# A change to a kernel

A Trainium2 kernel in raw Bass. Each change is traced through the code before it is run; then its result is given, and at the end why.

## The inputs

From the reference program:

~~~python
kernel_name = 'mk_metaformer_d2_conv_nchw128_r4_e8d652'
~~~

The reference program's inputs, by name, type and shape:

~~~text
x: float32 [8, 32, 64, 64]
L0_conv_w1_real: float32 [32, 32, 32, 32]
L0_conv_w1_imag: float32 [32, 32, 32, 32]
L0_conv_w2_real: float32 [32, 32, 32, 32]
L0_conv_w2_imag: float32 [32, 32, 32, 32]
L0_ffn_gate_w: float32 [16, 32]
L0_ffn_gate_b: float32 [16]
L0_ffn_weight1: float32 [16, 33, 128]
L0_ffn_weight2: float32 [16, 129, 32]
L1_conv_w_d: float32 [32, 32, 9]
L1_conv_b_d: float32 [32]
L1_conv_w_u: float32 [32, 32, 9]
L1_conv_b_u: float32 [32]
L1_conv_w_r: float32 [32, 32, 9]
L1_conv_b_r: float32 [32]
L1_conv_w_l: float32 [32, 32, 9]
L1_conv_b_l: float32 [32]
L1_ffn_gate_w: float32 [16, 32]
L1_ffn_gate_b: float32 [16]
L1_ffn_weight1: float32 [16, 33, 128]
L1_ffn_weight2: float32 [16, 129, 32]
~~~

## The kernel

This version passes the check below. Parts that the changes do not touch are left out, as marked.

~~~python
from contextlib import ExitStack
import numpy as np
import concourse.bass as bass
from concourse import mybir
B, C, H, W = 8, 32, 64, 64
P = 128
BL, BH = P // C, B * C // P
TOK = H * W
KY = W // 2
NE, NHID = 16, 128
Q = 4
HO = H // Q
TAPS = 9
NT = TOK // P
BANK = 512
NW = 4
WRUN = W // NW
HB, MO = B // 2, P // 2
KYC = 4
NCH = KY // KYC
X8 = H // 2 // Q
WCOLS = 2 * X8 * KYC * 2 * C
NF = BH * TOK
LN_C_EPS, LN_T_EPS = (1e-6, 1e-6), 1e-5
MASKED = -3.0e38
F32 = mybir.dt.float32
BF16 = mybir.dt.bfloat16
ALU = mybir.AluOpType
ACT = mybir.ActivationFunctionType
AX_X = mybir.AxisListType.X
def build_kernel(nc, x_in, dft, wspec, conv_w, conv_b, gate_w, gate_b, w1, w2, b2, own, out):
    with ExitStack() as ctx:
        def sb(name, shape, dt=F32):
            return ctx.enter_context(nc.sbuf_tensor(name, shape, dt))
        def sem(name):
            return ctx.enter_context(nc.semaphore(name))
        RA, RB, RCD = sb("RA", [P, NF]), sb("RB", [P, NF]), sb("RCD", [P, 2 * NF])
        RC, RD = RCD[:, 0:NF], RCD[:, NF:2 * NF]
        RE = sb("RE", [P, 3 * WCOLS])
        PS = ctx.enter_context(nc.psum_tensor("PS", [P, 8, BANK], F32))
        dft_sb = sb("dft_sb", [P, 6, P])
        centre, ident, fwd_w, fwd_h, inv_h, inv_w = (dft_sb[:, i, :] for i in range(6))
        own_sb = sb("own_sb", [P, B])
        conv_sb = sb("conv_sb", [P, 4, 3, P])
        convb_sb, negb_sb = sb("convb_sb", [P, 4]), sb("negb_sb", [P, 4])
        gate_sb = sb("gate_sb", [P, 2, BL * NE])
        proj = sb("proj", [P, 2, P + BL * NE])
        gateb_sb = sb("gateb_sb", [P, 2])
        w1_sb = sb("w1_sb", [C + 1, NE, NHID])
        w2_sb, b2_sb = sb("w2_sb", [P, 2, NE, C]), sb("b2_sb", [C, 2, NE])
        eps_sb = sb("eps_sb", [P, 2])
        sums, std, rstd = sb("sums", [P, 256]), sb("std", [P, 256]), sb("rstd", [P, 256])
        cand, top8 = sb("cand", [P, 4 * 8]), sb("top8", [P, 8])
        negmax, expsum, rsum = sb("negmax", [P, 1]), sb("expsum", [P, 1]), sb("rsum", [P, 1])
        ones = sb("ones", [1, C])
        rs_row, rs_rep = sb("rs_row", [1, P]), sb("rs_rep", [C, P])
        pooled = sb("pooled", [C + 1, B, NE])
        hid = sb("hid", [P, NE, B])
        eout = sb("eout", [C, B, NE])
        espread = sb("espread", [P, B, C])
        warm = sb("warm", [P, P], BF16)
        s_x = [sem(f"x_loaded{i}") for i in range(8)]
        s_dft, s_par = sem("dft_loaded"), sem("params_loaded")
# ... lines 64 to 67 left out
        s_gp, s_gpc = sem("gate_projected"), sem("gate_copied")
# ... lines 69 to 85 left out
        s_rt, s_rr = sem("rsum_turned"), sem("rsum_row_copied")
        s_rb, s_rp = sem("rsum_spread"), sem("rsum_rep_copied")
        s_pl, s_pc = sem("pooled_full"), sem("pooled_copied")
        s_h, s_g = sem("hidden_full"), sem("gelu_done")
        s_o, s_ob = sem("experts_full"), sem("experts_biased")
        s_ot, s_os = sem("experts_turned"), sem("experts_spread")
        s_sc, s_ad = sem("scatter_full"), sem("scatter_added")
        s_ff, s_fd = sem("follower_full"), sem("follower_drained")
        s_st, s_cv = sem("state_ready"), sem("conv_ready")
        s_row, s_arc, s_pad = sem("row_fetched"), sem("row_archived"), sem("state_zeroed")
        s_ph = [sem(f"columns_in{j}") for j in range(Q)]
        s_php = [sem(f"columns_in_pool{j}") for j in range(Q)]
        s_co = [sem(f"conv_out{i}") for i in range(NW)]
        s_cop = sem("conv_out_pool")
        s_x3, s_x3d, s_out = sem("conv_added_pool"), sem("conv_added_dve"), sem("stored")
        N_SET, N_PAR = 5, 7
        def blk(region, n):
            return region[:, n * P:(n + 1) * P]
        def banks(b0, nb):
            return PS[:, b0:b0 + nb, :].rearrange("p k c -> p (k c)")
        XB = RB[:, :].rearrange("p (s x z r q b) -> p s x z r q b", s=2, x=X8, z=2 * KYC, r=2, q=Q)
        Z = RCD[:, :].rearrange("p (c x w n) -> p c x w n", c=NCH, x=X8, w=2)
        V = RA[:, :].rearrange("p (c x a r n) -> p c x a r n", c=NCH, x=X8, a=2, r=2)
        V_of_b = RA[:, :].rearrange("p (c m b) -> p c m b", c=NCH, b=B)
        WR = RE[:, :].rearrange("p (s a x y n) -> p s a x y n", s=3, a=2, x=X8, y=KYC)
        imtmp = RE[:, 0:2 * 1024].rearrange("p (s n) -> p s n", s=2)
        square = RE[:, 2 * WCOLS:3 * WCOLS].rearrange("p (s n) -> p s n", s=2)
        LT = RD[:, 0:TOK].rearrange("p (t h n) -> p t h n", h=BH, t=NT)
        L = (RB[:, 0:TOK], RC[:, 0:TOK])
        L2, E = RD[:, 0:TOK], RD[:, TOK:2 * TOK]
        WTOK = RE[:, 0:WCOLS].rearrange("p (t n) -> p t n", t=NT)
        XW = RD.rearrange("p (i b o v) -> p i b o v", i=Q, b=B, o=HO)
        XV = RE[:, 0:NF].rearrange("p (j b o v) -> p j b o v", j=Q, b=B, o=HO)
        XF = RB[:, :].rearrange("p (v j b o) -> p (v j) b o", v=HO, j=Q, b=B)
        CO = RD.rearrange("p (k i w t o) -> p k i w t o", k=NW, i=Q, w=WRUN, t=BH)
        X3 = RA[:, :].rearrange("p (k t i w o) -> p k t i w o", k=NW, t=BH, i=Q, w=WRUN)
        state = RE[:, 2 * WCOLS + 3072:2 * WCOLS + 3072 + 4 * B * (HO + 2)].rearrange(
            "p (s b v) -> p s b v", s=4, b=B)
        rowb = RE[:, NF:NF + 4 * P].rearrange("p (s b v) -> p s b v", s=4, b=B)
        def by_run(ap, k):
            return ap.rearrange("p (o i w) -> p i w o", o=HO, i=Q)[:, :, W - WRUN * (k + 1):W - WRUN * k, :]
        G_T1 = 0
        G_LT = (8, 12)
        LN0, EX0 = (0, 16), (8, 24)
        POOL_GROUPS = (1, 3, 5)
        LNS, EXS = (0, 13), (8, 21)
        def slot(j):
            return banks(2 * (j % 4), 2)
        def wait_drained(eng, j):
            eng.wait_ge(s_da, j // 2 + 1)
            if j >= 1:
                eng.wait_ge(s_dd, (j + 1) // 2)
        def wait_one_drained(eng, j):
            eng.wait_ge(s_dd if j % 2 else s_da, j // 2 + 1)
        def turn_slot(g):
            return banks(2 * (g % 2), 2)
        def dft_slot(g):
            return banks(4 + 2 * (g % 2), 2)
        def f1_pairs(g, i):
            o = RC.rearrange("p (t k r h) -> p t h r k", t=BH, k=KY, r=2)[:, g // 4, 16 * (g % 4):16 * (g % 4) + 16]
            return [(o, i.rearrange("p (h r k) -> p h r k", r=2, k=KY))]
        def t1_pairs(j):
            g = j - G_T1
            return [(RA[:, 1024 * g:1024 * g + 1024], slot(j))]
        def xb_pairs(c, first):
            pairs = []
            for bl in (first, first + 1):
# ... lines 153 to 158 left out
        def z_bank(c, k):
            return RCD[:, 2048 * c + BANK * k:2048 * c + BANK * (k + 1)]
        def t2_pairs(c):
            pairs = []
            for bh in range(BH):
                o = RB[:, :].rearrange("p (t k b o) -> p t b k o", t=BH, k=KY, b=BL)[:, bh, :, KYC * c:KYC * c + KYC]
                i = turn_slot(c)[:, BANK * bh:BANK * (bh + 1)].rearrange("p (b y o) -> p b y o", b=BL, y=KYC)
                pairs.append((o, i))
            return pairs
        def if2_pairs(g):
            o = RD.rearrange("p (t h r k) -> p t k r h", t=BH, h=H, r=2)[:, g % 2, 8 * (g // 2):8 * (g // 2) + 8]
            return [(o, dft_slot(g).rearrange("p (k r h) -> p k r h", k=8, r=2))]
        def t3_pairs(g):
            return [(RB[:, 1024 * g:1024 * g + 1024], turn_slot(g))]
        def xw_pairs(g, i):
            i = i.rearrange("p (b o i v) -> p i b o v", b=BL, o=4, i=Q)
            return [(XW[:, k, :, 4 * (g % 4):4 * (g % 4) + 4, :].rearrange("p (b t) o v -> p t b o v", t=BH)[:, g // 4],
                     i[:, k]) for k in range(Q)]
        FED = (5, 9)
        def ln_slot(g):
            return banks(2 * (g % 4), 2)
        def lt_pair(l, j):
            g = j - G_LT[l]
            if l == 0:
                return L[0][:, 1024 * g:1024 * g + 1024], slot(j)
            return by_run(L[1], g), slot(j).rearrange("p (i w o) -> p i w o", i=Q, w=WRUN)
        def part(x, l, g):
            if l == 0:
                return x[:, 1024 * g:1024 * g + 1024]
            return x.rearrange("p (h w) -> p h w", w=W)[:, :, W - WRUN * (g + 1):W - WRUN * g]
        CW = (E, RC[:, TOK:2 * TOK])
        def centred(l, g):
            return RB[:, 1024 * (7 - g):1024 * (8 - g)] if l else RA[:, 1024 * g:1024 * g + 1024]
        def row_count(s, t):
            return 127 * (s // 2) + 63 * (s % 2) + t + 1
        def half_count(s, t, h):
            return 2 * row_count(s, t) - 1 + h
        def state_slot(s, u):
            return (u + 3 * (s % 2)) % 4
        def conv_bank(u, h):
            return PS[:, 2 * h + u % 2, 0:HB * HO].rearrange("p (b v) -> p b v", b=HB)
        def row_at(image, s, q, u):
            if s % 2:
                q, u = HO - 1 - q, Q - 1 - u
            if image is XF:
                return XF[:, bass.ds(Q * q + u, 1)].rearrange("p a b o -> p (a b) o")
            qs = bass.ds(q, 1)
            if image is XW:
                return XW[:, u, :, qs, :].rearrange("p b o v -> p b (o v)")
            return XV[:, u, :, :, qs].rearrange("p b o v -> p b (o v)")
        SRC, DST = (XW, XW, XV, XF), (XW, XW, XF, XF)
        MOVED = (5, 5, 4, 2)
        def on_pool(n, m):
            return m == 3 or (m == 2 and n % 2 == 0)
        def wait_columns(eng, j):
            share = sum(on_pool(j, i) for i in range(Q))
            eng.wait_ge(s_ph[j], 16 * (Q * len(MOVED) - share))
            eng.wait_ge(s_php[j], 16 * share)
        def move_rows(eng, n, mine, sems):
            o1 = HO - sum(MOVED[:n])
            o0 = o1 - MOVED[n]
            eng.wait_ge(s_arc, 63 + 63 - Q * o0)
            for j in range(Q):
                for i in range(Q):
                    if mine(j, i):
                        eng.dma_start(XV[C * i:C * i + C, j, :, o0:o1, :],
                                      XW[C * j:C * j + C, i, :, o0:o1, :]).then_inc(sems[j], 16)
        def move_columns(eng, v0, v1, mine, done):
            k = NW - 1 - v0 // (HO // NW)
            w0 = Q * v0 % WRUN
            eng.wait_ge(s_arc, 3 * 63 + 63 - Q * v0)
            for i in range(Q):
                for bl in range(BL):
                    if mine(i, bl):
                        eng.dma_start(CO[C * bl:C * bl + C, k, i, w0:w0 + Q * (v1 - v0)],
                                      XF[C * i:C * i + C, Q * v0:Q * v1, BH * bl:BH * bl + BH, :]
                                      ).then_inc(done, 16)
        def add_conv(eng, k, bh, done):
            eng.tensor_tensor(X3[:, k, bh], CO[:, k, :, :, bh], by_run(RC[:, TOK * bh:TOK * (bh + 1)], k),
                              ALU.add).then_inc(done, 1)
        block = ctx.enter_context(nc.Block())
        @block.sync
        def _(sp):
            for g in range(8):
                sp.dma_start(RA[:, 1024 * g:1024 * g + 1024], x_in[:, 1024 * g:1024 * g + 1024]).then_inc(s_x[g], 16)
            for c in range(2):
                sp.dma_start(RE[:, WCOLS * c:WCOLS * (c + 1)], wspec[c]).then_inc(s_wc[c], 16)
            for o, i in ((conv_sb, conv_w), (convb_sb, conv_b), (gate_sb, gate_w), (gateb_sb, gate_b),
                         (w2_sb, w2), (b2_sb, b2), (own_sb, own)):
                sp.dma_start(o[:], i).then_inc(s_par, 16)
            sp.dma_start(w1_sb[:], w1[0]).then_inc(s_w1[0], 16)
            for c in range(2, NCH):
                if c == 2:
                    sp.wait_ge(s_sum, 8)
                else:
                    sp.wait_ge(s_mix, 4 * (c - 2))
                sp.dma_start(RE[:, WCOLS * (c % 3):WCOLS * (c % 3 + 1)], wspec[c]).then_inc(s_wc[c % 3], 16)
            sp.wait_ge(s_t0, NCH)
            sp.wait_ge(s_t1, NCH)
            sp.dma_start(RC, x_in).then_inc(s_xr, 16)
            sp.wait_ge(s_h, 1)
            sp.dma_start(w1_sb[:], w1[1]).then_inc(s_w1[1], 16)
            for n in range(len(MOVED)):
                move_rows(sp, n, lambda j, i: n < len(MOVED) - 1 or not on_pool(j, i), s_ph)
            for k in range(3):
                move_columns(sp, 12 - 4 * k, 16 - 4 * k, lambda i, bl: True, s_co[k])
            move_columns(sp, 2, 4, lambda i, bl: True, s_co[3])
            move_columns(sp, 0, 2, lambda i, bl: not on_pool(i, bl), s_co[3])
            for i in range(2 * NW):
                halves = out.rearrange("p (k t a n) -> p k a t n", k=NW, t=BH, a=2)
                done = RA[:, :].rearrange("p (k t a n) -> p k a t n", k=NW, t=BH, a=2)
                sp.wait_ge(s_ad, 16 + 2 * (i + 1))
                sp.dma_start(halves[:, i // 2, i % 2], done[:, i // 2, i % 2]).then_inc(s_out, 16)
            sp.wait_ge(s_out, 16 * 2 * NW)
        @block.gpsimd
        def _(pool):
            pool.memset(RB[:, :], 0.0).then_inc(s_zero, 1)
            def squares(l):
                for g in POOL_GROUPS:
                    pool.wait_ge(s_xc, 8 * l + g + 1)
                    pool.wait_ge(s_sum, EX0[l] + g - 1)
                    xc = centred(l, g)
                    pool.tensor_tensor(square[:, 1, 0:1024], xc, xc, ALU.mult).then_inc(s_sqp, 1)
            squares(0)
            pool.memset(state, 0.0).then_inc(s_pad, 1)
            move_rows(pool, len(MOVED) - 1, on_pool, s_php)
            for k in range(NW - 1):
                pool.wait_ge(s_co[k], 16 * Q * BL)
                for bh in range(BH):
                    add_conv(pool, k, bh, s_x3)
            move_columns(pool, 0, 2, on_pool, s_cop)
            squares(1)
        @block.tensor
        def _(pe):
            def group(j, ins, rhs):
                for n, lhs in enumerate(ins):
                    if rhs is None:
                        m = pe.transpose(blk(slot(j), n), lhs, ident)
                    else:
                        m = pe.matmul(blk(slot(j), n), lhs, rhs, start=True, stop=True)
                m.then_inc(s_full, 1)
            def centre_group(ln, g):
                if ln == 0:
                    pe.wait_ge(s_x[g], 16)
                else:
                    pe.wait_ge(s_ad, 2 * g + 2 if g < 2 else 16)
                if g >= 4:
                    pe.wait_ge(s_fd, 8 * ln + g - 3)
                for n in range(8):
                    if ln == 0:
# ... lines 309 to 314 left out
            def norm_tokens(ln, follow):
                def follower(g):
                    pe.wait_ge(s_nrm, 8 * ln + g + 1)
                    follow(g).then_inc(s_ff, 1)
                if ln == 1:
                    follower(0)
                for g in range(2 * ln, 4):
                    centre_group(ln, g)
                for g in range(ln, 8):
                    follower(g)
                    if 1 <= g < 5:
                        centre_group(ln, g + 3)
            def keep_warm(bank, n):
                for _ in range(n):
                    pe.matmul(PS[:, bank, 0:P], warm[:, :], warm[:, :], start=True, stop=True)
# ... lines 330 to 332 left out
            def dft_w(g):
                for n in range(8):
                    m = pe.matmul(blk(ln_slot(g), n), blk(RD, 8 * g + n), fwd_w, start=True, stop=True)
                return m
            norm_tokens(0, dft_w)
            pe.wait_ge(s_fd, 8)
            pe.wait_ge(s_par, 16 * N_PAR)
            for l in range(2):
                m = pe.matmul(PS[:, 6 + l, 0:BL * NE], centre, gate_sb[:, l, :], start=True, stop=True)
            m.then_inc(s_gp, 1)
            for g in range(8):
                if g == 3:
                    pe.wait_ge(s_gpc, 1)
                if g >= 4:
                    wait_one_drained(pe, G_T1 + g - 4)
# ... lines 348 to 361 left out
            def mix(c):
# ... lines 363 to 365 left out
                for k in range(4):
                    if c >= 1:
                        pe.wait_ge(s_md if k < 2 else s_ma, 2 * (c - 1) + k % 2 + 1)
                    for n in range(8):
                        x, y = divmod(8 * k + n, KYC)
# ... lines 371 to 383 left out
            for c in range(NCH):
                if c == 0:
                    pe.wait_ge(s_xbd, NCH)
                    pe.wait_ge(s_xba, NCH)
                pe.wait_ge(s_md, 2 * NCH if c else 2)
                pe.wait_ge(s_ma, 2 * NCH if c else 2)
                for w, full, read in ((1, s_t1, s_tmp), (0, s_t0, s_comb)):
                    if c >= 2:
# ... lines 392 to 396 left out
            def turn(g, ins):
                for n, lhs in enumerate(ins):
                    m = pe.transpose(blk(turn_slot(g), n), lhs, ident)
                m.then_inc(s_tf, 1)
            def turn_spectrum(c):
                pe.wait_ge(s_comb, max(c + 1, NCH - 1))
                if c >= 2:
                    pe.wait_ge(s_td, c - 1)
                turn(c, [V_of_b[:, c, :, b] for b in range(B)])
            def dft_h(g):
                pe.wait_ge(s_td, 2 * (g // 2) + 2)
                if g >= 2:
                    pe.wait_ge(s_dr, g - 1)
                for n in range(8):
                    m = pe.matmul(blk(dft_slot(g), n), blk(RB, KY * (g % 2) + 8 * (g // 2) + n), inv_h,
                                  start=True, stop=True)
                m.then_inc(s_df, 1)
# ... lines 414 to 422 left out
            def turn_image(g):
                if g == 0:
                    pe.wait_ge(s_dr, 7)
                if g == 4:
                    pe.wait_ge(s_dr, 8)
                pe.wait_ge(s_td, 8 + max(g - 1, 0))
                turn(g, [blk(RD, 8 * g + n) for n in range(8)])
            def dft_w_back(g):
                pe.wait_ge(s_td, 8 + g + 1)
                if g < 2:
                    pe.wait_ge(s_dr, 7 + g)
                else:
                    pe.wait_ge(s_res, g - 1)
                for n in range(8):
                    m = pe.matmul(blk(dft_slot(g), n), blk(RB, 8 * g + n), inv_w, start=True, stop=True)
                m.then_inc(s_if1, 1)
            turn_image(0)
            turn_image(1)
            for g in range(8):
                dft_w_back(g)
                if g + 2 < 8:
                    turn_image(g + 2)
            def experts(l):
                if l == 0:
                    pe.wait_ge(s_gpc, 3)
                    pe.wait_ge(s_res, 6)
                    keep_warm(0, 16)
                    pe.wait_ge(s_res, 8)
                if l == 1:
                    pe.wait_ge(s_st, half_count(3, H - 1, 1))
                for g in range(8):
                    if l == 1:
                        if g < 6:
                            pe.wait_ge(s_x3, 2 * (g // 2) + 2)
                        else:
                            pe.wait_ge(s_x3d, g - 5)
                    if g >= 2:
                        pe.wait_ge(s_xc, 8 * l + g - 1)
                    for n in range(8):
                        t, bh = 8 * (g // 2) + n, g % 2
                        src = blk(RC, bh * NT + t) if l == 0 else blk(RA, 8 * g + n)
                        m = pe.matmul(PS[:, 4 * (g % 2) + n // 2, 192 * (n % 2):192 * (n % 2) + 192], src,
                                      proj[:, l, :], start=True, stop=True)
                    m.then_inc(s_pr, 1)
                for g in range(4):
# ... lines 468 to 473 left out
                pe.wait_ge(s_rs, l + 1)
                pe.transpose(PS[0:1, 6, 0:P], rsum[:, :], ident).then_inc(s_rt, 1)
                def pool_tokens(g):
                    pe.wait_ge(s_wtd, 4 * l + g + 1)
# ... lines 478 to 486 left out
                for g in range(4):
                    pe.wait_ge(s_ord if l else s_msk, g + 1)
                    if g >= 2:
                        pe.wait_ge(s_wtd, 4 * l + g - 1)
# ... lines 491 to 495 left out
                    if g == 1:
                        pe.wait_ge(s_rr, l + 1)
                        pe.matmul(PS[0:C, 7, 0:P], ones[:, :], rs_row[:, :], start=True, stop=True).then_inc(s_rb, 1)
                    if g >= 1:
                        pool_tokens(g - 1)
# ... lines 501 to 521 left out
                for k in range(16):
                    if k >= 4:
                        pe.wait_ge(s_ad, 16 * l + k - 3)
                    if l == 0:
                        bh, ch = divmod(k, 8)
                    else:
                        ch, bh = divmod(k, 2)
                    rhs = CW[l][:, ch * BANK:(ch + 1) * BANK]
                    pe.matmul(PS[:, 4 + k % 4, :], espread[:, BL * bh:BL * bh + BL, :].rearrange("p b o -> p (b o)"), rhs,
                              start=True, stop=True).then_inc(s_sc, 1)
                    if l == 0 and k in FED:
                        centre_group(1, FED.index(k))
            experts(0)
            def turn_rows(g):
                for n in range(8):
                    bl, hb = divmod(n, 2)
                    m = pe.transpose(blk(ln_slot(g), n), blk(RA, 8 * g + BL * hb + bl), ident)
                return m
            norm_tokens(1, turn_rows)
            pe.wait_ge(s_fd, 16)
            pe.wait_ge(s_pad, 1)
            for s in range(4):
                def step(q, u):
                    for h in range(2):
                        pe.wait_ge(s_st, half_count(s, Q * q + u - 1, h))
                        for d in range(3):
                            prev = state[:, state_slot(s, u - 1), HB * h:HB * (h + 1), d:d + HO]
                            for o in range(2):
                                m = pe.matmul(conv_bank(u, h)[MO * o:MO * (o + 1)],
                                              conv_sb[:, s, d, MO * o:MO * (o + 1)], prev,
                                              start=(d == 0), stop=(d == 2))
                        m.then_inc(s_cv, 1)
                for u in range(1, Q):
                    step(0, u)
                with pe.Fori(1, HO) as q:
                    for u in range(Q):
                        step(q, u)
            experts(1)
        @block.scalar
        def _(act):
            act.dma_start(dft_sb[:], dft).then_inc(s_dft, 16)
            def root(n, first, width, eps):
                act.wait_ge(s_sum, n + 1)
                act.activation(std[:, first:first + width], sums[:, first:first + width], ACT.Sqrt, bias=eps,
                               scale=1.0 / C).then_inc(s_std, 1)
            def norm_tokens(ln, pairs):
                def drain_follower(g):
                    act.wait_ge(s_ff, 8 * ln + g + 1)
                    for o, i in pairs(g, ln_slot(g)):
                        m = act.copy(o, i)
                    m.then_inc(s_fd, 1)
                for g in range(8):
                    if g == 4 - 2 * ln:
                        drain_follower(0)
                    if g >= 4:
                        drain_follower(g - 3)
                    act.wait_ge(s_cen, 8 * ln + g + 1)
                    if LN0[ln] + g >= 2:
                        act.wait_ge(s_sum, LN0[ln] + g - 1)
                    act.activation(square[:, g % 2, 0:1024], ln_slot(g), ACT.Square).then_inc(s_sq, 1)
                    if ln == 1 and g < 2:
                        root(LN0[1] + g, 32 * g, 32, eps_sb[:, 0:1])
                    elif g >= 1 + 2 * ln:
                        root(LN0[ln] + g - 1, 32 * (g - 1), 32, eps_sb[:, 0:1])
                root(LN0[ln] + 7, 224, 32, eps_sb[:, 0:1])
                for g in range(5, 8):
                    drain_follower(g)
            def drain(j, pairs):
                act.wait_ge(s_full, j + 1)
                for o, i in pairs(j):
                    m = act.copy(o, i)
                m.then_inc(s_da, 1)
# ... lines 594 to 607 left out
            for c in range(NCH):
                if c + 1 < NCH:
                    spread(c + 1)
                for k in (2, 3):
                    act.wait_ge(s_mix, 4 * c + k + 1)
                    act.copy(z_bank(c, k), PS[:, 4 + k, :]).then_inc(s_ma, 1)
            for c in range(NCH):
                act.wait_ge(s_t1, c + 1)
                if c >= 2:
                    act.wait_ge(s_comb, c - 1)
                act.copy(imtmp[:, c % 2, :], banks(4 * (c % 2) + 2, 2)).then_inc(s_tmp, 1)
            for first, pairs in ((0, t2_pairs), (8, t3_pairs)):
                for g in range(8):
                    act.wait_ge(s_tf, first + g + 1)
                    for o, i in pairs(g):
                        m = act.copy(o, i)
                    m.then_inc(s_td, 1)
            def experts(l):
                for g in range(8):
                    act.wait_ge(s_pr, 8 * l + g + 1)
                    xc = PS[:, 4 * (g % 2):4 * (g % 2) + 4, 0:384].rearrange("p k (j n) -> p k j n", j=2)[:, :, :, 0:P]
                    t0, bh = 8 * (g // 2), g % 2
                    raw = PS[:, 4 * (g % 2):4 * (g % 2) + 4, 0:384].rearrange("p k (j n) -> p k j n", j=2)[:, :, :, P:]
                    act.copy(LT[:, t0:t0 + 8, bh, :].rearrange("p (k j) n -> p k j n", j=2), raw)
                    if g not in POOL_GROUPS:
                        act.wait_ge(s_sum, EX0[l] + g - 1)
                        act.activation(square[:, g % 2, 0:1024].rearrange("p (k j n) -> p k j n", k=4, j=2), xc,
                                       ACT.Square).then_inc(s_sq, 1)
                    act.copy(centred(l, g).rearrange("p (k j n) -> p k j n", k=4, j=2), xc).then_inc(s_xc, 1)
                    if g >= 1:
                        root(EX0[l] + g - 1, 32 * (g - 1), 32, eps_sb[:, 1:2])
                root(EX0[l] + 7, 224, 32, eps_sb[:, 1:2])
                for j in range(G_LT[l], G_LT[l] + 4):
                    act.wait_ge(s_full, j + 1)
                    o, i = lt_pair(l, j)
                    act.activation(o, i, ACT.Identity, bias=gateb_sb[:, l:l + 1]).then_inc(s_ld, 1)
                act.wait_ge(s_nm, l + 1)
                act.activation(E, L[l], ACT.Exp, bias=negmax[:, :], accum_out=expsum[:, :]).then_inc(s_exp, 1)
                if l == 1:
                    for k in range(NW):
                        act.wait_ge(s_msk, 4 + k + 1)
                        act.copy(CW[1][:, 1024 * k:1024 * k + 1024].rearrange("p (i w o) -> p i w o", i=Q, w=WRUN),
                                 by_run(E, k)).then_inc(s_ord, 1)
                act.wait_ge(s_rt, l + 1)
                act.copy(rs_row[:, :], PS[0:1, 6, 0:P]).then_inc(s_rr, 1)
                act.wait_ge(s_rb, l + 1)
                act.copy(rs_rep[:, :], PS[0:C, 7, 0:P]).then_inc(s_rp, 1)
                act.wait_ge(s_h, l + 1)
                act.activation(hid[:, :, :].rearrange("p e b -> p (e b)"), PS[:, 6, 0:P], ACT.Gelu).then_inc(s_g, 1)
            act.wait_ge(s_par, 16 * N_PAR)
            experts(0)
            norm_tokens(1, xw_pairs)
            for s in range(4):
                def fetch(s, q, u):
                    act.activation(rowb[:, u], row_at(SRC[s], s, q, u), ACT.Identity,
                                   bias=convb_sb[:, s:s + 1]).then_inc(s_row, 1)
                def archive(q, u):
                    act.copy(row_at(DST[s], s, q, u), state[:, state_slot(s, u), :, 1:1 + HO]).then_inc(s_arc, 1)
                def step(q, u):
                    act.wait_ge(s_st, half_count(s, Q * q + u, 1))
                    fetch(s, q + (u + 2) // Q, (u + 2) % Q)
                    archive(q, u)
                def last(u):
                    act.wait_ge(s_st, half_count(s, H - Q + u, 1))
                    archive(HO - 1, u)
                if s == 0:
                    act.wait_ge(s_fd, 16)
                    fetch(s, 0, 1)
                    fetch(s, 0, 2)
                elif s == 2:
                    wait_columns(act, 0)
                    act.copy(XF[:, 0], XV[:, 0, :, :, 0])
                    for u in (1, 2):
                        wait_columns(act, u)
                        fetch(s, 0, u)
                    wait_columns(act, 3)
                for u in range(1, Q):
                    step(0, u)
                with act.Fori(1, HO - 1) as q:
                    for u in range(Q):
                        step(q, u)
                step(HO - 1, 0)
                step(HO - 1, 1)
                last(2)
                if s % 2 == 0:
                    act.wait_ge(s_arc, 63 * s + 62)
                    fetch(s + 1, 0, 1)
                last(3)
                if s % 2 == 0:
                    fetch(s + 1, 0, 2)
            experts(1)
        @block.vector
        def _(dve):
            dve.memset(eps_sb[:, 0:1], LN_C_EPS[0]).then_inc(s_set, 1)
            dve.memset(eps_sb[:, 1:2], LN_T_EPS).then_inc(s_set, 1)
            dve.memset(ones[:, :], 1.0).then_inc(s_set, 1)
            dve.memset(pooled[C:C + 1, :, :], 1.0).then_inc(s_set, 1)
            dve.memset(warm[:, :], 0.0).then_inc(s_set, 1)
            def norm_tokens(ln):
                def total(g):
                    dve.wait_ge(s_sq, LNS[ln] + g + 1)
                    dve.tensor_reduce(sums[:, 32 * g:32 * g + 32],
                                      square[:, g % 2, 0:1024].rearrange("p (a c) -> p a c", c=C), AX_X,
                                      ALU.add).then_inc(s_sum, 1)
                def norm(g):
                    r = rstd[:, 32 * g:32 * g + 32]
                    dve.wait_ge(s_std, LN0[ln] + g + 1)
                    dve.reciprocal(r, std[:, 32 * g:32 * g + 32]).then_inc(s_rec, 1)
                    dve.wait_ge(s_rec, LN0[ln] + g + 1)
                    if ln == 0:
                        m = dve.tensor_tensor(RD[:, 1024 * g:1024 * g + 1024].rearrange("p (a c) -> p a c", c=C),
                                              ln_slot(g).rearrange("p (a c) -> p a c", c=C),
                                              r.unsqueeze(2).to_broadcast([P, 32, C]), ALU.mult)
                    else:
                        for hb in range(2):
                            k = slice(BANK * hb, BANK * (hb + 1))
                            m = dve.tensor_tensor(
                                RA[:, 1024 * g:1024 * g + 1024][:, k].rearrange("p (b j c) -> p j b c", b=BL, j=Q),
                                ln_slot(g)[:, k].rearrange("p (j b c) -> p j b c", b=BL, j=Q),
                                r[:, 16 * hb:16 * hb + 16].rearrange("p (j b) -> p j b", b=BL).unsqueeze(3)
                                .to_broadcast([P, Q, BL, C]), ALU.mult)
                    m.then_inc(s_nrm, 1)
                def add_experts(first, last):
                    for k in range(first, last):
                        x2 = RC[:, BANK * k:BANK * (k + 1)]
                        dve.wait_ge(s_sc, k + 1)
                        dve.tensor_tensor(x2, PS[:, 4 + k % 4, :], x2, ALU.add).then_inc(s_ad, 1)
                if ln == 0:
                    total(0)
                    total(1)
                    norm(0)
                    total(2)
                    norm(1)
                    total(3)
                    norm(2)
                else:
                    add_experts(0, FED[0] + 1)
                    total(0)
                    add_experts(FED[0] + 1, FED[1] + 1)
                    norm(0)
                    total(1)
                    add_experts(FED[1] + 1, 16)
                    norm(1)
                    total(2)
                    total(3)
                    norm(2)
                for g in range(3, 8):
                    if g < 7:
                        total(g + 1)
                    norm(g)
            def drain(j, pairs):
                dve.wait_ge(s_full, j + 1)
                for o, i in pairs(j):
                    m = dve.tensor_copy(o, i)
                m.then_inc(s_dd, 1)
            norm_tokens(0)
            dve.wait_ge(s_gp, 1)
            dve.tensor_copy(proj[:, :, P:], PS[:, 6:8, 0:BL * NE]).then_inc(s_gpc, 1)
            for j in range(G_T1 + 1, G_T1 + 8, 2):
                drain(j, t1_pairs)
# ... lines 768 to 774 left out
                    m = dve.tensor_copy(o, i)
                m.then_inc(s_xbd, 1)
            spread(0)
            for c in range(NCH):
                if c + 1 < NCH:
                    spread(c + 1)
                for k in (0, 1):
                    dve.wait_ge(s_mix, 4 * c + k + 1)
                    dve.tensor_copy(z_bank(c, k), PS[:, 4 + k, :]).then_inc(s_md, 1)
            dve.tensor_scalar(negb_sb[:, :], convb_sb[:, :], -1.0, None, ALU.mult).then_inc(s_gpc, 1)
            dve.tensor_copy(proj[:, :, 0:P], centre.unsqueeze(1).to_broadcast([P, 2, P])).then_inc(s_gpc, 1)
            for c in range(NCH):
                dve.wait_ge(s_t0, c + 1)
                dve.wait_ge(s_tmp, c + 1)
                by_re = banks(4 * (c % 2), 2).rearrange("p (x a r n) -> p x a r n", x=X8, a=2, r=2)
                by_im = imtmp[:, c % 2, :].rearrange("p (x a r n) -> p x a r n", x=X8, a=2, r=2)
                dve.tensor_tensor(V[:, c, :, :, 0, :], by_re[:, :, :, 0, :], by_im[:, :, :, 1, :], ALU.subtract)
                dve.tensor_tensor(V[:, c, :, :, 1, :], by_re[:, :, :, 1, :], by_im[:, :, :, 0, :],
                                  ALU.add).then_inc(s_comb, 1)
# ... lines 794 to 803 left out
            def experts(l):
                def total(g):
                    if g in POOL_GROUPS:
                        dve.wait_ge(s_sqp, 3 * l + g // 2 + 1)
                    else:
                        dve.wait_ge(s_sq, EXS[l] + (g + 1) // 2 + 1)
                    dve.tensor_reduce(sums[:, 32 * g:32 * g + 32],
                                      square[:, g % 2, 0:1024].rearrange("p (a c) -> p a c", c=C), AX_X,
                                      ALU.add).then_inc(s_sum, 1)
                def scale(g):
# ... lines 814 to 819 left out
                    lt = LT[:, t0:t0 + 8, bh, :].rearrange("p t (b e) -> p t b e", e=NE)
                    dve.tensor_tensor(lt, lt, r.unsqueeze(3).to_broadcast([P, 8, BL, NE]), ALU.mult).then_inc(s_lg, 1)
                total(0)
                if l == 1:
# ... lines 824 to 838 left out
                dve.wait_ge(s_mx, l + 1)
                dve.tensor_scalar(negmax[:, :], top8[:, 0:1], -1.0, None, ALU.mult).then_inc(s_nm, 1)
                dve.match_replace(L2, top8[:, :], L[l], MASKED).then_inc(s_rep, 1)
                dve.wait_ge(s_exp, l + 1)
                dve.reciprocal(rsum[:, :], expsum[:, :]).then_inc(s_rs, 1)
                dve.wait_ge(s_rep, l + 1)
                def mask(g):
                    left, chosen = (part(x, l, g) for x in (L2, E))
                    dve.scalar_tensor_tensor(out=chosen, in0=left, scalar=MASKED / 2, in1=chosen,
                                             op0=ALU.is_le, op1=ALU.mult).then_inc(s_msk, 1)
                def weigh(g):
                    dve.wait_ge(s_wt, 4 * l + g + 1)
                    dve.tensor_tensor(WTOK[:, 8 * g:8 * g + 8, :].rearrange("p t (b e) -> p (t b) e", e=NE),
                                      banks(2 * (g % 2), 2).rearrange("p (a e) -> p a e", e=NE),
                                      rstd[:, 64 * g:64 * g + 64].unsqueeze(2).to_broadcast([P, 64, NE]),
                                      ALU.mult).then_inc(s_wtd, 1)
                mask(0)
                mask(1)
# ... lines 857 to 875 left out
                dve.tensor_tensor(eout[:, :, :].rearrange("p b e -> p e b"),
                                  PS[0:C, 7, 0:P].rearrange("p (e b) -> p e b", b=B),
                                  b2_sb[:, l, :].unsqueeze(2).to_broadcast([C, NE, B]), ALU.add).then_inc(s_ob, 1)
                dve.wait_ge(s_ot, l + 1)
                dve.scalar_tensor_tensor(out=espread[:, :, :],
                                         in0=PS[:, 4, 0:C].unsqueeze(1).to_broadcast([P, B, C]),
                                         scalar=rsum[:, :], in1=own_sb[:, :].unsqueeze(2).to_broadcast([P, B, C]),
                                         op0=ALU.mult, op1=ALU.mult).then_inc(s_os, 1)
                if l == 1:
                    for k in range(16):
                        dve.wait_ge(s_sc, 16 + k + 1)
                        run, half, bh = k // 4, k // 2 % 2, k % 2
                        x4 = RA[:, 2048 * run + 1024 * bh + BANK * half:2048 * run + 1024 * bh + BANK * (half + 1)]
                        dve.tensor_tensor(x4, PS[:, 4 + k % 4, :], x4, ALU.add).then_inc(s_ad, 1)
            experts(0)
            norm_tokens(1)
            for s in range(4):
                if s % 2 == 0:
                    if s == 0:
                        dve.wait_ge(s_pad, 1)
                        dve.wait_ge(s_fd, 16)
                    else:
                        wait_columns(dve, 0)
                    for h in range(2):
                        k = slice(HB * h, HB * (h + 1))
                        dve.tensor_copy(state[:, 0, k, 1:1 + HO], row_at(SRC[s], s, 0, 0)[:, k, :]).then_inc(s_st, 1)
                def step(q, u):
                    dve.wait_ge(s_row, 63 * s + Q * q + u)
                    for h in range(2):
                        k = slice(HB * h, HB * (h + 1))
                        dve.wait_ge(s_cv, 2 * (63 * s + Q * q + u - 1) + h + 1)
                        dve.scalar_tensor_tensor(out=state[:, state_slot(s, u), k, 1:1 + HO], in0=conv_bank(u, h),
                                                 scalar=negb_sb[:, s:s + 1], in1=rowb[:, u, k],
                                                 op0=ALU.max, op1=ALU.add).then_inc(s_st, 1)
                for u in range(1, Q):
                    step(0, u)
                with dve.Fori(1, HO) as q:
                    for u in range(Q):
                        step(q, u)
            experts(1)
def dft_tables():
    f = np.float64
    centre = np.eye(P, dtype=f) - np.kron(np.eye(BL), np.full((C, C), 1.0 / C))
    w, ky = np.arange(W), np.arange(KY)
    a = 2 * np.pi * np.outer(w, ky) / W
    fwd_w = np.kron(np.eye(2), np.concatenate([np.cos(a), -np.sin(a)], 1) / W)
    h, kx = np.arange(H), np.arange(H)
    a = 2 * np.pi * np.outer(h, kx) / H
    c, s = np.cos(a), np.sin(a)
    full = np.array([[c, -s], [s, c]]) / H
    fwd_h = full.transpose(0, 2, 3, 1).reshape(2, H, 2, Q, X8, 2)
    fwd_h = fwd_h.transpose(0, 1, 2, 3, 5, 4).reshape(P, P)
    inv = np.array([[c, s], [-s, c]])
    inv_h = inv.transpose(3, 0, 1, 2).reshape(2, Q, X8, 2, 2, H)
    inv_h = inv_h.transpose(2, 0, 3, 1, 4, 5).reshape(P, P)
    a = 2 * np.pi * np.outer(ky, w) / W
    twice = np.where(ky == 0, 1.0, 2.0)[:, None]
    inv_w = np.kron(np.eye(2), np.concatenate([twice * np.cos(a), -twice * np.sin(a)], 0))
    return np.ascontiguousarray(np.stack([centre, np.eye(P), fwd_w, fwd_h, inv_h, inv_w], 1).astype(np.float32))
def banded(w):
    m = np.zeros((Q, C, 3, Q, C), w.dtype)
    for d in range(3):
        for i in range(Q):
            for j in range(Q):
                k = Q * (d - 1) + i - j + TAPS // 2
                if 0 <= k < TAPS:
                    m[i, :, d, j, :] = w[:, :, k].T
    return m.reshape(P, 3, P)
def kernel(**inputs):
# ... lines 945 to 951 left out
    conv_b = np.stack([np.tile(a[f"L1_conv_b_{s}"], Q) for s in "durl"], 1)
# ... lines 953 to 956 left out
    gate_b = np.stack([np.tile(a[f"L{l}_ffn_gate_b"], B) for l in range(2)], 1)
# ... lines 958 to 965 left out
    args = [nc.dram_tensor(k, v.shape, F32, kind="ExternalInput").ap() for k, v in arrays.items()]
    args.append(nc.dram_tensor("out", (P, NF), F32, kind="ExternalOutput").ap())
# ... lines 968 to 973 left out
~~~

## The check

Each version is built for the chip and then run in the instruction-level simulator with its race detector on. The run must end, and the outputs must be finite and agree with the reference within bounds. A version can fail by a data race, a semaphore race, a deadlock, NaN or inf, wrong values, a read of memory that it has not written, or a refusal by the build. The simulator fills memory that was never written with NaN and refuses most reads of bytes that still belong to an earlier tile.

## Change 1, to the kernel above

~~~diff
--- before.py
+++ after.py
@@ -15,7 +15,10 @@
 BANK = 512
 NW = 4
 WRUN = W // NW
-HB, MO = B // 2, P // 2
+MO = P // 2
+CHAINS = ((0, 3), (3, 6), (6, 8))
+OC = P // 4
+SEEDS = ((0, 2), (2, 3))
 KYC = 4
 NCH = KY // KYC
 X8 = H // 2 // Q
@@ -42,7 +45,7 @@
         centre, ident, fwd_w, fwd_h, inv_h, inv_w = (dft_sb[:, i, :] for i in range(6))
         own_sb = sb("own_sb", [P, B])
         conv_sb = sb("conv_sb", [P, 4, 3, P])
-        convb_sb, negb_sb = sb("convb_sb", [P, 4]), sb("negb_sb", [P, 4])
+        convb_sb = sb("convb_sb", [P, 4])
         gate_sb = sb("gate_sb", [P, 2, BL * NE])
         proj = sb("proj", [P, 2, P + BL * NE])
         gateb_sb = sb("gateb_sb", [P, 2])
@@ -92,7 +95,8 @@
         s_sc, s_ad = sem("scatter_full"), sem("scatter_added")
         s_ff, s_fd = sem("follower_full"), sem("follower_drained")
         s_st, s_cv = sem("state_ready"), sem("conv_ready")
-        s_row, s_arc, s_pad = sem("row_fetched"), sem("row_archived"), sem("state_zeroed")
+        s_seed, s_arc, s_pad = sem("bias_in_bank"), sem("row_archived"), sem("state_zeroed")
+        s_bits = sem("banks_written")
         s_ph = [sem(f"columns_in{j}") for j in range(Q)]
         s_php = [sem(f"columns_in_pool{j}") for j in range(Q)]
         s_co = [sem(f"conv_out{i}") for i in range(NW)]
@@ -121,7 +125,6 @@
         X3 = RA[:, :].rearrange("p (k t i w o) -> p k t i w o", k=NW, t=BH, i=Q, w=WRUN)
         state = RE[:, 2 * WCOLS + 3072:2 * WCOLS + 3072 + 4 * B * (HO + 2)].rearrange(
             "p (s b v) -> p s b v", s=4, b=B)
-        rowb = RE[:, NF:NF + 4 * P].rearrange("p (s b v) -> p s b v", s=4, b=B)
         def by_run(ap, k):
             return ap.rearrange("p (o i w) -> p i w o", o=HO, i=Q)[:, :, W - WRUN * (k + 1):W - WRUN * k, :]
         G_T1 = 0
@@ -191,21 +194,28 @@
             return RB[:, 1024 * (7 - g):1024 * (8 - g)] if l else RA[:, 1024 * g:1024 * g + 1024]
         def row_count(s, t):
             return 127 * (s // 2) + 63 * (s % 2) + t + 1
-        def half_count(s, t, h):
-            return 2 * row_count(s, t) - 1 + h
+        def state_count(s, t, c):
+            return len(CHAINS) * (row_count(s, t) - 1) + c + 1
+        def seed_of(c):
+            return next(i for i, (c0, c1) in enumerate(SEEDS) if c0 <= c < c1)
         def state_slot(s, u):
             return (u + 3 * (s % 2)) % 4
-        def conv_bank(u, h):
-            return PS[:, 2 * h + u % 2, 0:HB * HO].rearrange("p (b v) -> p b v", b=HB)
+        def conv_bank(s, u, c):
+            b0, b1 = CHAINS[c]
+            c0, c1 = SEEDS[seed_of(c)]
+            bank = 2 * c0 + (s + u + 1) % 2 * (c1 - c0) + c - c0
+            return PS[:, bank, 0:(b1 - b0) * HO].rearrange("p (b v) -> p b v", v=HO)
+        def archive_row(eng, s, q, u):
+            eng.wait_ge(s_st, state_count(s, Q * q + u, len(CHAINS) - 1))
+            return row_at(DST[s], s, q, u), state[:, state_slot(s, u), :, 1:1 + HO]
         def row_at(image, s, q, u):
             if s % 2:
                 q, u = HO - 1 - q, Q - 1 - u
             if image is XF:
-                return XF[:, bass.ds(Q * q + u, 1)].rearrange("p a b o -> p (a b) o")
-            qs = bass.ds(q, 1)
+                return XF[:, Q * q + u]
             if image is XW:
-                return XW[:, u, :, qs, :].rearrange("p b o v -> p b (o v)")
-            return XV[:, u, :, :, qs].rearrange("p b o v -> p b (o v)")
+                return XW[:, u, :, q, :]
+            return XV[:, u, :, :, q]
         SRC, DST = (XW, XW, XV, XF), (XW, XW, XF, XF)
         MOVED = (5, 5, 4, 2)
         def on_pool(n, m):
@@ -281,7 +291,16 @@
                     pool.tensor_tensor(square[:, 1, 0:1024], xc, xc, ALU.mult).then_inc(s_sqp, 1)
             squares(0)
             pool.memset(state, 0.0).then_inc(s_pad, 1)
-            move_rows(pool, len(MOVED) - 1, on_pool, s_php)
+            def archive(s, q, u):
+                o, i = archive_row(pool, s, q, u)
+                pool.tensor_copy(o, i).then_inc(s_arc, 1)
+            for s in range(3):
+                if s == 2:
+                    move_rows(pool, len(MOVED) - 1, on_pool, s_php)
+                    wait_columns(pool, 0)
+                    pool.tensor_copy(XF[:, 0], XV[:, 0, :, :, 0])
+                for r in range(1, H):
+                    archive(s, r // Q, r % Q)
             for k in range(NW - 1):
                 pool.wait_ge(s_co[k], 16 * Q * BL)
                 for bh in range(BH):
@@ -444,12 +463,12 @@
                     turn_image(g + 2)
             def experts(l):
                 if l == 0:
-                    pe.wait_ge(s_gpc, 3)
+                    pe.wait_ge(s_gpc, 2)
                     pe.wait_ge(s_res, 6)
                     keep_warm(0, 16)
                     pe.wait_ge(s_res, 8)
                 if l == 1:
-                    pe.wait_ge(s_st, half_count(3, H - 1, 1))
+                    pe.wait_ge(s_st, state_count(3, H - 1, len(CHAINS) - 1))
                 for g in range(8):
                     if l == 1:
                         if g < 6:
@@ -540,16 +559,20 @@
             norm_tokens(1, turn_rows)
             pe.wait_ge(s_fd, 16)
             pe.wait_ge(s_pad, 1)
+            for bank in range(2 * len(CHAINS)):
+                m = pe.matmul(PS[:, bank, 0:P], warm[:, :], warm[:, :], start=True, stop=True)
+            m.then_inc(s_bits, 1)
             for s in range(4):
                 def step(q, u):
-                    for h in range(2):
-                        pe.wait_ge(s_st, half_count(s, Q * q + u - 1, h))
+                    for c, (b0, b1) in enumerate(CHAINS):
+                        if c == SEEDS[seed_of(c)][0]:
+                            pe.wait_ge(s_seed, len(SEEDS) * (63 * s + Q * q + u - 1) + seed_of(c) + 1)
+                        pe.wait_ge(s_st, state_count(s, Q * q + u - 1, c))
                         for d in range(3):
-                            prev = state[:, state_slot(s, u - 1), HB * h:HB * (h + 1), d:d + HO]
-                            for o in range(2):
-                                m = pe.matmul(conv_bank(u, h)[MO * o:MO * (o + 1)],
-                                              conv_sb[:, s, d, MO * o:MO * (o + 1)], prev,
-                                              start=(d == 0), stop=(d == 2))
+                            prev = state[:, state_slot(s, u - 1), b0:b1, d:d + HO]
+                            for o in range(0, P, OC):
+                                m = pe.matmul(conv_bank(s, u, c)[o:o + OC], conv_sb[:, s, d, o:o + OC], prev,
+                                              start=False, stop=(d == 2), skip_group_check=True)
                         m.then_inc(s_cv, 1)
                 for u in range(1, Q):
                     step(0, u)
@@ -657,44 +680,27 @@
             act.wait_ge(s_par, 16 * N_PAR)
             experts(0)
             norm_tokens(1, xw_pairs)
+            def seed(s, u, i):
+                c0, c1 = SEEDS[i]
+                n = (CHAINS[c0][1] - CHAINS[c0][0]) * HO
+                first = 2 * c0 + (s + u + 1) % 2 * (c1 - c0)
+                banks_of = PS[:, first:first + c1 - c0, 0:n]
+                act.copy(banks_of, convb_sb[:, s:s + 1].unsqueeze(2).to_broadcast([P, c1 - c0, n])).then_inc(s_seed, 1)
+            act.wait_ge(s_bits, 1)
+            for u in (1, 2):
+                for i in range(len(SEEDS)):
+                    seed(0, u, i)
             for s in range(4):
-                def fetch(s, q, u):
-                    act.activation(rowb[:, u], row_at(SRC[s], s, q, u), ACT.Identity,
-                                   bias=convb_sb[:, s:s + 1]).then_inc(s_row, 1)
-                def archive(q, u):
-                    act.copy(row_at(DST[s], s, q, u), state[:, state_slot(s, u), :, 1:1 + HO]).then_inc(s_arc, 1)
-                def step(q, u):
-                    act.wait_ge(s_st, half_count(s, Q * q + u, 1))
-                    fetch(s, q + (u + 2) // Q, (u + 2) % Q)
-                    archive(q, u)
-                def last(u):
-                    act.wait_ge(s_st, half_count(s, H - Q + u, 1))
-                    archive(HO - 1, u)
-                if s == 0:
-                    act.wait_ge(s_fd, 16)
-                    fetch(s, 0, 1)
-                    fetch(s, 0, 2)
-                elif s == 2:
-                    wait_columns(act, 0)
-                    act.copy(XF[:, 0], XV[:, 0, :, :, 0])
-                    for u in (1, 2):
-                        wait_columns(act, u)
-                        fetch(s, 0, u)
-                    wait_columns(act, 3)
-                for u in range(1, Q):
-                    step(0, u)
-                with act.Fori(1, HO - 1) as q:
-                    for u in range(Q):
-                        step(q, u)
-                step(HO - 1, 0)
-                step(HO - 1, 1)
-                last(2)
-                if s % 2 == 0:
-                    act.wait_ge(s_arc, 63 * s + 62)
-                    fetch(s + 1, 0, 1)
-                last(3)
-                if s % 2 == 0:
-                    fetch(s + 1, 0, 2)
+                def step(q, u, after):
+                    if after < 4:
+                        for i, (c0, c1) in enumerate(SEEDS):
+                            act.wait_ge(s_st, state_count(s, Q * q + u, c1 - 1))
+                            seed(after, u if after == s else u - 1, i)
+                    if s == 3:
+                        o, i = archive_row(act, s, q, u)
+                        act.copy(o, i).then_inc(s_arc, 1)
+                for r in range(1, H):
+                    step(r // Q, r % Q, s if r < H - 2 else s + 1)
             experts(1)
         @block.vector
         def _(dve):
@@ -781,7 +787,6 @@
                 for k in (0, 1):
                     dve.wait_ge(s_mix, 4 * c + k + 1)
                     dve.tensor_copy(z_bank(c, k), PS[:, 4 + k, :]).then_inc(s_md, 1)
-            dve.tensor_scalar(negb_sb[:, :], convb_sb[:, :], -1.0, None, ALU.mult).then_inc(s_gpc, 1)
             dve.tensor_copy(proj[:, :, 0:P], centre.unsqueeze(1).to_broadcast([P, 2, P])).then_inc(s_gpc, 1)
             for c in range(NCH):
                 dve.wait_ge(s_t0, c + 1)
@@ -896,22 +901,22 @@
                         dve.wait_ge(s_fd, 16)
                     else:
                         wait_columns(dve, 0)
-                    for h in range(2):
-                        k = slice(HB * h, HB * (h + 1))
-                        dve.tensor_copy(state[:, 0, k, 1:1 + HO], row_at(SRC[s], s, 0, 0)[:, k, :]).then_inc(s_st, 1)
+                    for b0, b1 in CHAINS:
+                        dve.tensor_copy(state[:, 0, b0:b1, 1:1 + HO], row_at(SRC[s], s, 0, 0)[:, b0:b1, :]).then_inc(s_st, 1)
+                else:
+                    dve.wait_ge(s_arc, 63 * (s - 1) + 62)
                 def step(q, u):
-                    dve.wait_ge(s_row, 63 * s + Q * q + u)
-                    for h in range(2):
-                        k = slice(HB * h, HB * (h + 1))
-                        dve.wait_ge(s_cv, 2 * (63 * s + Q * q + u - 1) + h + 1)
-                        dve.scalar_tensor_tensor(out=state[:, state_slot(s, u), k, 1:1 + HO], in0=conv_bank(u, h),
-                                                 scalar=negb_sb[:, s:s + 1], in1=rowb[:, u, k],
+                    if 63 * s + Q * q + u > Q:
+                        dve.wait_ge(s_arc, 63 * s + Q * q + u - Q)
+                    for c, (b0, b1) in enumerate(CHAINS):
+                        dve.wait_ge(s_cv, len(CHAINS) * (63 * s + Q * q + u - 1) + c + 1)
+                        dve.scalar_tensor_tensor(out=state[:, state_slot(s, u), b0:b1, 1:1 + HO], in0=conv_bank(s, u, c),
+                                                 scalar=0.0, in1=row_at(SRC[s], s, q, u)[:, b0:b1, :],
                                                  op0=ALU.max, op1=ALU.add).then_inc(s_st, 1)
-                for u in range(1, Q):
-                    step(0, u)
-                with dve.Fori(1, HO) as q:
-                    for u in range(Q):
-                        step(q, u)
+                for r in range(1, H):
+                    if s == 2 and r < Q:
+                        wait_columns(dve, r)
+                    step(r // Q, r % Q)
             experts(1)
 def dft_tables():
     f = np.float64
~~~

### Trace

1. Hunks in order.
- Constants: `HB` goes; `CHAINS = ((0,3),(3,6),(6,8))`, `OC = 32`, `SEEDS = ((0,2),(2,3))` arrive.
- `negb_sb` goes.
- `s_row` becomes `s_seed`; `s_bits` is new.
- `rowb` goes.
- `half_count` becomes `state_count`; `conv_bank(s,u,c)` uses banks 0 to 5; `archive_row` is new; `row_at` takes plain indices.
- Pool: archives for s = 0..2, plus the copy of `XF[:, 0]`.
- PE: `s_gpc` wait is 2; final count through `state_count`; six `warm` matmuls; conv with `start=False`.
- ACT: `seed` replaces `fetch`; archives only for s = 3.
- DVE: `negb` op goes; `step` takes bias from the bank and image directly; unrolled; new `s_arc` waits.

2. `s_gpc`. Increments are the gate copy (1) and the `proj[:, :, 0:P]` copy (2). With the negb increment gone, the wait for 2 is met by the same last producer. Closed.

3. Banks. Parity is (s+u+1)%2. Row (0,1) has parity 0: chains 0,1,2 in banks 0,1,4. Row (0,2): banks 2,3,5. Row (0,63), u=3: parity 0. Row (1,1): parity 1. The alternation holds across the phase change. The `seed` call at row r reuses row r's parity, for row r+2. At r=62, `seed(s+1, 1)` has parity (s+3)%2, equal to (s+63)%2; at r=63, `seed(s+1, 2)` has (s+4)%2, equal to (s+64)%2. At s=3 the last two rows give `after` 4 and seed nothing.

4. Could ACT's seed meet DVE or PE in a bank? The seed waits `state_count(s, r, c1 - 1)`, after DVE has read both banks 0 and 1 (or 2 and 3) of row r; PE is then done with those banks for row r, and row r+1 uses the other parity. PE waits `s_seed >= 2*(63s+r-1)+i+1`: row (0,1) needs 1 and 2, the first two seeds; row (0,2) needs 3 and 4. Row (3,63) needs 503 and 504, and 252 rows times 2 is 504. No collision.

5. Does accumulation with `start=False` add to the seed? The PSUM page of the Trainium skill says that a matmul without `first_mm` adds where the bit is set and that ScalarE writes leave the bits alone. The `warm` matmuls use M=128 and columns 0:128 of banks 0 to 5, so bits for columns 0:48 are set in all four quadrants. No `start=True` touches those banks until the conv ends. The `s_bits` wait orders ACT's first seed after the zeros land. Before them PE has waited `s_fd >= 16`, so the layer norm banks are drained.

6. Operands. `convb_sb[:, s:s+1].unsqueeze(2).to_broadcast([P,2,48])` matches `PS[:, first:first+2, 0:48]`; the last group is [P,1,32]. Each is an fp32 write by ScalarE. Conv output is 32 partitions at starts 0, 32, 64, 96, with 48 or 32 columns. DVE's `in0` is the only PSUM tensor input, `in1` is SBUF. The sum is max(conv + b, 0) + x, equal to the old max(conv, -b) + (x + b). Values hold.

7. `s_st` counts. `row_count` gives 1 for (0,0), 64 for (0,63), 65 for (1,1), 128 for (2,0), 254 for (3,63). Times 3 chains, PE for (1,1) chain 0 waits 3*63+1 = 190, the first chain of (0,63). Agreed with DVE's increments. PE's `Fori` uses q only in linear wait counts; `conv_bank` depends on s, u and c, not on q, and Q is even, so parity is fixed per body.

8. State slots. With g = 63s + r the slot is g%4 for s = 0 and 1. DVE at (1,1), g=64, writes slot 0, last held by g=60, and waits `s_arc >= 60`. At s=2 row 0 goes to slot 0 after `wait_columns(dve, 0)`, whose last DMAs wait `s_arc >= 126`. Row (2,5) waits 127, the archive of (2,1). These waits are met by Pool's increments alone, in Pool order.

9. Image reads. (1,1) reads XW row 62, archived as count 62; DVE waits 62 for s=1. (3,1) reads XF row 62, count 188; DVE waits 63*2+62 = 188. Pool's `XF[:, 0]` copy follows `wait_columns(pool, 0)`. DVE waits columns j before rows 0 to 3 of s=2. Pool's own last `move_rows` needs 126, which its own archives deliver. No cycle is found.

10. Who increments `s_arc`? Pool: `pool.tensor_copy(o, i).then_inc(s_arc, 1)` for `s in range(3)`, total 189. ACT: `if s == 3: ... act.copy(o, i).then_inc(s_arc, 1)`, 63 more. Is Pool's last increment, archive (2,63), ordered before ACT's first, archive (3,1)?
- ACT waits `s_st >= state_count(3,1,2)` = 3*191+3 = 576, from DVE's row (3,1).
- DVE's row (3,1) has waited `s_arc >= 188` at the phase start, and 189+1-4 = 186.
- Count 188 is Pool's archive (2,62). Archive (2,63) is not included, and nothing else observes it.
So no edge joins archive (2,63) with ACT's (3,1).

11. Which wait does this harm? DVE at (3,2) waits 187, at (3,3) 188, at (3,4) 189. The 189 is meant to be archive (2,63), because (3,4) writes slot (0+3)%4 = 3 and (2,63) sits in slot 3. With Pool at 188 and archive (2,63) still pending, ACT's (3,1), possible once `s_st` reads 576, brings `s_arc` to 189. DVE then passes and may overwrite slot 3 while Pool reads it. Either increment meets the wait.

12. Could a later wait restore order? DVE (3,5) needs 190, which ACT's (3,1) and (3,2) supply. SP's `move_columns` for k=0 waits 189+63-48 = 204, which 188 Pool and 16 ACT increments also meet, though XF row 63 is Pool's write. The ambiguity persists. The old code had ACT alone increment `s_arc`.

13. Remaining places. ACT in `experts(1)` follows its own archives; PE there waits for the last state, after all seeds were consumed. Left-out parts of `experts` and `mix` are not named by the diff, and nothing is inferred from them.

14. Weighing. Arithmetic, seeding, banks and slots hold. The one fault is `s_arc` with two unordered incrementers around 189. Actual timing likely lets Pool finish first, so values would be right, but the ordering is missing on every schedule. The slot 3 overwrite is a data race that follows from the same wait; the ambiguous semaphore comes before it. The forecast is a semaphore race.

Verdict before the run: it fails with a semaphore race (chance of passing: 7 in 100).

### Result

The version failed with a semaphore race.

~~~text
SemaphoreRace: DVE (I-8188) waits for semaphore $179 row_archived >= 189, which can be met by Pool (I-645) (incremented it to 189) and also by Activation (I-5970) (incremented it to 190), Activation (I-5976) (incremented it to 191): on hardware the wait may pass after either.
~~~

## Trying a fix

Steps 10 and 11 found it: the `row_archived >= 189` wait is DVE's at (3,4). Pool's increment to 189 is archive (2,63); Activation's to 190 and 191 come from `s == 3`. Activation must observe 189 before its first increment; waiting there leaves DVE's waits alone.

~~~diff
--- before.py
+++ after.py
@@ -700,4 +700,6 @@
                         o, i = archive_row(act, s, q, u)
                         act.copy(o, i).then_inc(s_arc, 1)
+                if s == 3:
+                    act.wait_ge(s_arc, 63 * s)
                 for r in range(1, H):
                     step(r // Q, r % Q, s if r < H - 2 else s + 1)
~~~

Pool supplies exactly 189 increments, so the new wait cannot be met by Activation, and each later one follows everything that DVE's 189 and SP's 204 count. No cycle arises: archive (2,63) needs only DVE's row (2,63), whose bank is seeded already, and the seeds for (3,1) and (3,2) precede the wait. The remaining risk is a fault in the seeded banks or image reads that the race report hid; the trace found none. Chance of passing: 85 in 100.

The patched version passed the check.

The run confirms that waiting for 189 on ACT removes the race; the patched version was not run on a chip. The patch cures the fault, but `seed` for row (3,3) now also waits for Pool's last archive.

"Activation must observe 189" is too strong: DVE's wait before row (3,1), `63 * (s - 1) + 62`, raised by one, would also give the order. Activation's first fifteen later increments are among SP's 204, not after them.

## Why change 1 failed

The deciding rule lies behind the message: an increment that a wait for at least a count did not count is safe when it is ordered after the wait or after the increments that the wait counted. Before the change, the program order of ACT, the one incrementer, gave that order.

A chip is exposed: the Trainium skill's overview says that engines run in parallel and meet only through semaphores. Row (3,4) writes slot 3, which Pool's last archive reads. Three DVE rows of slack probably hide it; wrong data on a chip was not run.

The trace in hindsight. Step 10 decided it, and step 11 put it on the right wait. The recounts of both hold: `state_count(3,1,2)` = 3 × 191 + 3 = 576, phase start 188, slot 3 for both rows; so does 204 for the first column move in step 12.

The result settles the semaphore doubt. The slot 3 overwrite and the XF row 63 read, named as consequences, are not in the message. The patched version orders both, since a count of 189 or more on `s_arc` now implies that Pool's archive (2,63) is done. It keeps the seeding, banks and chains, so its pass supports steps 3 to 7 in the simulator only.

To carry over. When work that increments one counting semaphore is split between two engines by phase, check for each wait near the handover that every increment it does not count is ordered after that wait or after the increments that it counts. Ordering the second engine's first increment after the first engine's last one is one way to get this. A wait for one less than the last count does not give that order.
